# A change to a kernel

A Trainium2 kernel in Tile for eight cores. Each change is traced through the code before it is run; then its result is given, and at the end why.

## The kernel

This version passes the check below.

~~~python
import ml_dtypes
import numpy as np
import concourse.bass as bass
import concourse.tile as tile
from concourse import mybir
from concourse.kernels.custom_comms.mesh import (
    tile_mesh_allgather_device,
    tile_mesh_alltoall_device,
)
F32 = mybir.dt.float32
BF16 = mybir.dt.bfloat16
U16 = mybir.dt.uint16
ACTF = mybir.ActivationFunctionType
ALU = mybir.AluOpType
AX = mybir.AxisListType
GROUP = [list(range(8))]
ALL8 = ("core_a", "core_b", "hbm")
NT = 16
NB = 4
NE = 32
def input_shard_spec():
    return {
        "L0_attn_W_z": (ALL8, None),
        "L0_attn_W_b": (ALL8, None),
        "L0_attn_W_a": (ALL8, None),
        "L0_attn_dt_bias": (ALL8,),
        "L0_attn_A_log": (ALL8,),
    }
def _host_consts():
    i = np.arange(128)
    r = i % 64
    t = np.arange(64)
    same = (i[:, None] // 64) == (i[None, :] // 64)
    ident = np.eye(128, dtype=np.float32)
    idc = (r[:, None] == t[None, :]).astype(np.float32)
    neg = np.where(r[:, None] > t[None, :], -30000.0, 0.0).astype(np.float32)
    tri = (r[:, None] <= t[None, :]).astype(np.float32)
    tribd = (same & (i[:, None] <= i[None, :])).astype(np.float32)
    onesbd = same.astype(np.float32)
    cb = np.concatenate([ident, idc, neg], axis=1).astype(ml_dtypes.bfloat16)
    cf = np.concatenate([ident, onesbd, tribd, tri], axis=1).astype(np.float32)
    ms = []
    for k in range(6):
        s = 1 << k
        m = (
            (r[:, None] // (2 * s) == t[None, :] // (2 * s))
            & (r[:, None] % (2 * s) >= s)
            & (t[None, :] % (2 * s) < s)
        )
        ms.append(m.astype(np.uint16))
    return cb, cf, np.concatenate(ms, axis=1)
def bc(ap, shape):
    return ap.to_broadcast(shape)
def kernel(tc: tile.TileContext, ins: dict, outs: list, dbg=None) -> None:
    nc = tc.nc
    V, S, G, T = nc.vector, nc.scalar, nc.gpsimd, nc.tensor
    x = ins["L0_attn_x"]
    out = outs[0]
    cb_np, cf_np, mk_np = _host_consts()
    cb_d = nc.inline_tensor(cb_np, name="cb_const")
    cf_d = nc.inline_tensor(cf_np, name="cf_const")
    mk_d = nc.inline_tensor(mk_np, name="mk_const")
    with (
        tc.tile_pool(name="const", bufs=1) as cp,
        tc.tile_pool(name="work", bufs=2) as wp,
        tc.tile_pool(name="psw", bufs=6, space=bass.MemoryType.PSUM) as psw,
        tc.tile_pool(name="psc", bufs=2, space=bass.MemoryType.PSUM) as psc,
    ):
        def pw(shape, dt=F32):
            return psw.tile(shape, dt, tag="w", name="w")
        mh = cp.tile([128, 1], F32, name="mh")
        V.memset(mh[:], -0.5)
        def rsqrt(dst, src, eps):
            G.tensor_scalar(dst, src, eps, None, ALU.add)
            G.tensor_tensor(dst, dst, bc(mh[:], list(dst.shape)), ALU.pow)
        xs = cp.tile([128, NT, 256], BF16, name="xs")
        xv = x[0].rearrange("(j p) d -> p j d", p=128)
        for q in range(4):
            nc.sync.dma_start(out=xs[:, 4 * q : 4 * q + 4, :], in_=xv[:, 4 * q : 4 * q + 4, :])
        cb = cp.tile([128, 256], BF16, name="cb")
        nc.scalar.dma_start(out=cb[:], in_=cb_d[:, :])
        cf = cp.tile([128, 448], F32, name="cf")
        nc.scalar.dma_start(out=cf[:], in_=cf_d[:, :])
        mk = cp.tile([128, 6, 64], U16, name="mk")
        nc.scalar.dma_start(out=mk[:].rearrange("p a b -> p (a b)"), in_=mk_d[:, :])
        identb, idc, neg = cb[:, 0:128], cb[:, 128:192], cb[:, 192:256]
        identf, onesbd, tribd, tri = cf[:, 0:128], cf[:, 128:256], cf[:, 256:384], cf[:, 384:448]
        pid = nc.sync.partition_id()
        Wqkv, cw = ins["L0_attn_W_qkv"], ins["L0_attn_conv_w"]
        wqk = cp.tile([128, 256], BF16, name="wqk")
        wv = cp.tile([128, 256], BF16, name="wv")
        cwq = cp.tile([128, 4], BF16, name="cwq")
        cwv = cp.tile([128, 4], BF16, name="cwv")
        nc.sync.dma_start(out=wqk[0:64, :], in_=Wqkv[bass.ds(pid * 64, 64), :])
        nc.sync.dma_start(out=wqk[64:128, :], in_=Wqkv[bass.ds(pid * 64 + 512, 64), :])
        nc.sync.dma_start(out=wv[:], in_=Wqkv[bass.ds(pid * 128 + 1024, 128), :])
        nc.sync.dma_start(out=cwq[0:64, :], in_=cw[bass.ds(pid * 64, 64), 0, :])
        nc.sync.dma_start(out=cwq[64:128, :], in_=cw[bass.ds(pid * 64 + 512, 64), 0, :])
        nc.sync.dma_start(out=cwv[:], in_=cw[bass.ds(pid * 128 + 1024, 128), 0, :])
        wz = cp.tile([128, 256], BF16, name="wz")
        nc.scalar.dma_start(out=wz[:], in_=ins["L0_attn_W_z"][:, :])
        wba = cp.tile([4, 256], BF16, name="wba")
        nc.scalar.dma_start(out=wba[0:2, :], in_=ins["L0_attn_W_b"][:, :])
        nc.scalar.dma_start(out=wba[2:4, :], in_=ins["L0_attn_W_a"][:, :])
        dtA = cp.tile([128, 2, 2], BF16, name="dtA")
        nc.scalar.dma_start(out=dtA[:, 0, :], in_=ins["L0_attn_dt_bias"][:].partition_broadcast(128))
        nc.scalar.dma_start(out=dtA[:, 1, :], in_=ins["L0_attn_A_log"][:].partition_broadcast(128))
        xown = cp.tile([128, 2, 256], BF16, name="xown")
        for j in range(2):
            nc.sync.dma_start(out=xown[:, j, :], in_=x[0, bass.ds(pid * 128 + 1024 * j, 128), :])
        wo_n = cp.tile([128, 2, 1024], BF16, name="wo_n")
        nc.gpsimd.dma_start(out=wo_n[:], in_=ins["L0_attn_W_out"].rearrange("(a p) c -> p a c", p=128))
        nrm = cp.tile([128, 1], BF16, name="nrm")
        for h in range(2):
            nc.gpsimd.dma_start(out=nrm[64 * h : 64 * h + 64, :], in_=ins["L0_attn_norm_weight"][:].unsqueeze(1))
        fnw = cp.tile([128, 2], BF16, name="fnw")
        nc.gpsimd.dma_start(out=fnw[:], in_=ins["L0_ffn_norm_w"][:].rearrange("(k p) -> p k", p=128))
        rw = cp.tile([32, 256], BF16, name="rw")
        nc.gpsimd.dma_start(out=rw[:], in_=ins["L0_ffn_router_w"][:, :])
        w1 = cp.tile([128, NE + 2, 2, 256], BF16, name="w1")
        w2 = cp.tile([128, NE + 2, 256], BF16, name="w2")
        w1v = ins["L0_ffn_w1"].rearrange("e (k p) f -> p e k f", p=128)
        w2v = ins["L0_ffn_w2"].rearrange("e p f -> p e f")
        for q in range(8):
            for k in range(2):
                nc.gpsimd.dma_start(out=w1[:, 4 * q : 4 * q + 4, k, :], in_=w1v[:, 4 * q : 4 * q + 4, k, :])
            nc.gpsimd.dma_start(out=w2[:, 4 * q : 4 * q + 4, :], in_=w2v[:, 4 * q : 4 * q + 4, :])
        for i, nm in enumerate(("L0_ffn_sg", "L0_ffn_su")):
            v = ins[nm].rearrange("(k p) (e f) -> p e k f", p=128, e=2)
            for e in range(2):
                nc.gpsimd.dma_start(out=w1[:, NE + e, :, 128 * i : 128 * i + 128], in_=v[:, e, :, :])
        nc.gpsimd.dma_start(out=w2[:, NE : NE + 2, :], in_=ins["L0_ffn_sd"].rearrange("(e p) f -> p e f", p=128))
        cwf = cp.tile([128, 2, 4], F32, name="cwf")
        V.tensor_copy(cwf[:, 0, :], cwq[:])
        V.tensor_copy(cwf[:, 1, :], cwv[:])
        wsc = cp.tile([128, 2, 4, 256], BF16, name="wsc")
        for i, w in enumerate((wqk, wv)):
            for tap in range(4):
                V.tensor_scalar(wsc[:, i, tap, :], w[:], cwf[:, i, tap : tap + 1], None, ALU.mult)
        WT = cp.tile([128, 2, 4, 256], BF16, name="WT")
        for tap in range(4):
            ps = pw([128, 2, 2, 128], BF16)
            for i in range(2):
                for k in range(2):
                    T.transpose(ps[:, k, i, :], wsc[:, i, tap, 128 * k : 128 * k + 128], identb)
            S.copy(WT[:, :, tap, :], ps[:].rearrange("p k i c -> p k (i c)"))
        ZT = cp.tile([128, 2, 132], BF16, name="ZT")
        ps = pw([128, 2, 132], BF16)
        for k in range(2):
            T.transpose(ps[:, k, 0:128], wz[:, 128 * k : 128 * k + 128], identb)
            T.transpose(ps[:, k, 128:132], wba[:, 128 * k : 128 * k + 128], identb[0:4, 0:4])
        S.copy(ZT[:], ps[:])
        st = cp.tile([128, NT, 6], F32, name="st")
        mv = cp.tile([128, NT, 2], F32, name="mv")
        rs = cp.tile([128, NT], F32, name="rs")
        xn = cp.tile([128, NT, 256], BF16, name="xn")
        xT = cp.tile([128, 2, 2056], BF16, name="xT")
        V.memset(xT[:, :, 0:3], 0.0)
        for q in range(4):
            sl = slice(4 * q, 4 * q + 4)
            for j in range(4 * q, 4 * q + 4):
                V.bn_stats(st[:, j, :], xs[:, j, :])
                V.bn_aggr(mv[:, j, :], st[:, j, :])
            rsqrt(rs[:, sl], mv[:, sl, 1], 1e-5)
            for j in range(4 * q, 4 * q + 4):
                eng = G if j % 2 else V
                eng.tensor_scalar(xn[:, j, :], xs[:, j, :], mv[:, j, 0:1], rs[:, j : j + 1], ALU.subtract, ALU.mult)
            ps = pw([128, 2, 4, 128], BF16)
            for j in range(4):
                for k in range(2):
                    T.transpose(ps[:, k, j, :], xn[:, 4 * q + j, 128 * k : 128 * k + 128], identb)
            S.copy(xT[:, :, 3 + 512 * q : 3 + 512 * q + 512], ps[:].rearrange("p k j t -> p k (j t)"))
        ps = pw([128, NT, 4])
        for j in range(NT):
            for k in range(2):
                T.matmul(ps[:, j, :], lhsT=xT[:, k, 3 + 128 * j : 131 + 128 * j], rhs=ZT[:, k, 128:132],
                         start=(k == 0), stop=(k == 1))
        y4 = cp.tile([128, NT, 4], F32, name="y4")
        V.tensor_copy(y4[:, :, 0:2], ps[:, :, 0:2])
        V.tensor_tensor(y4[:, :, 2:4], ps[:, :, 2:4], bc(dtA[:, 0:1, :], [128, NT, 2]), ALU.add)
        ab = cp.tile([128, NT, 4], F32, name="ab")
        V.scalar_tensor_tensor(ab[:], y4[:], -1.0, y4[:], ALU.mult, ALU.min)
        nA = cp.tile([128, 1, 2], F32, name="nA")
        S.activation(nA[:, 0, :], dtA[:, 1, :], ACTF.Exp)
        S.activation(ab[:], ab[:], ACTF.Exp)
        S.activation(ab[:], ab[:], ACTF.Ln, bias=1.0)
        gg = cp.tile([128, NT, 2], F32, name="gg")
        lb = cp.tile([128, NT, 2], F32, name="lb")
        V.scalar_tensor_tensor(gg[:], y4[:, :, 2:4], 0.0, ab[:, :, 2:4], ALU.max, ALU.add)
        V.scalar_tensor_tensor(gg[:], gg[:], -1.0, bc(nA[:], [128, NT, 2]), ALU.mult, ALU.mult)
        V.scalar_tensor_tensor(lb[:], y4[:, :, 0:2], 0.0, ab[:, :, 0:2], ALU.min, ALU.subtract)
        ps = pw([128, 2, 32])
        ggf = gg[:].rearrange("p a b -> p (a b)")
        T.matmul(ps[:, 0, :], lhsT=tribd, rhs=ggf, start=True, stop=True)
        T.matmul(ps[:, 1, :], lhsT=onesbd, rhs=ggf, start=True, stop=True)
        cc = cp.tile([128, 32], F32, name="cc")
        ex = cp.tile([128, 3, 32], F32, name="ex")
        V.tensor_tensor(cc[:], lb[:].rearrange("p a b -> p (a b)"), ps[:, 0, :], ALU.subtract)
        V.tensor_copy(ex[:, 0:2, :], ps[:])
        V.tensor_tensor(ex[:, 2, :], ex[:, 1, :], cc[:], ALU.add)
        ee = cp.tile([128, 4, 32], F32, name="ee")
        S.activation(ee[:, 0:3, :], ex[:], ACTF.Exp)
        V.tensor_scalar(ee[:, 3, :], ee[:, 0, :], -1.0, None, ALU.mult)
        eG, eGC, eKB, eGn = ee[:, 0, :], ee[:, 1, :], ee[:, 2, :], ee[:, 3, :]
        YI = [[cp.tile([128, 8, 64], BF16, name=f"yi{k}_{b}") for k in range(6)] for b in range(2)]
        for b in range(2):
            for k in range(6):
                G.tensor_copy(YI[b][k][:], bc(idc.unsqueeze(1), [128, 8, 64]))
        Sst = cp.tile([128, NT + 1, 2, 64], BF16, name="Sst")
        V.memset(Sst[0:64, 0, :, :], 0.0)
        yTs = [cp.tile([128, 8, 128], BF16, name=f"yTs{j}") for j in range(2)]
        yR = [cp.tile([128, 8, 128], BF16, name=f"yR{j}") for j in range(2)]
        def tmm(ps, lhsT, rhs, **kw):
            for u in range(8):
                for c in range(2):
                    h = slice(64 * c, 64 * c + 64)
                    T.matmul(ps[h, u, :], lhsT=lhsT(h, u), rhs=rhs(h, u), start=True, stop=True)
        for b in range(NB):
            tok = 512 * b
            us = slice(8 * b, 8 * b + 8)
            par = b % 2
            sqk = wp.tile([128, 4, 2, 64], BF16, name="sqk")
            VK = wp.tile([128, 4, 2, 128], BF16, name="VK")
            KM = wp.tile([128, 4, 2, 128], BF16, name="KM")
            for hf in range(2):
                ps = pw([128, 2, 256])
                for pp in range(2):
                    n = 0
                    for tap in range(4):
                        for k in range(2):
                            c0 = tok + 128 * (2 * hf + pp) + tap
                            T.matmul(ps[:, pp, :], lhsT=xT[:, k, c0 : c0 + 128], rhs=WT[:, k, tap, :],
                                     start=(n == 0), stop=(n == 7))
                            n += 1
                th = wp.tile([128, 2, 256], BF16, name="th")
                S.activation(th[:], ps[:], ACTF.Tanh, scale=0.5)
                V.scalar_tensor_tensor(sqk[:, 2 * hf : 2 * hf + 2].rearrange("p a b c -> p a (b c)"),
                                       th[:, :, 0:128], 1.0, ps[:, :, 0:128], ALU.add, ALU.mult)
                V.scalar_tensor_tensor(VK[:, 2 * hf : 2 * hf + 2, :, 0:64],
                                       th[:, :, 128:256].rearrange("p a (b c) -> p a b c", b=2), 1.0,
                                       ps[:, :, 128:256].rearrange("p a (b c) -> p a b c", b=2), ALU.add, ALU.mult)
            ps = pw([128, 4, 128])
            for p in range(4):
                for k in range(2):
                    c0 = tok + 128 * p + 3
                    T.matmul(ps[:, p, :], lhsT=xT[:, k, c0 : c0 + 128], rhs=ZT[:, k, 0:128],
                             start=(k == 0), stop=(k == 1))
            thz = wp.tile([128, 4, 128], BF16, name="thz")
            zs = wp.tile([128, 8, 64], BF16, name="zs")
            S.activation(thz[:], ps[:], ACTF.Tanh, scale=0.5)
            V.scalar_tensor_tensor(zs[:].rearrange("p a b -> p (a b)"), thz[:].rearrange("p a b -> p (a b)"), 1.0,
                                   ps[:].rearrange("p a b -> p (a b)"), ALU.add, ALU.mult)
            sq = wp.tile([128, 8, 64], F32, name="sq", tag="sq")
            sv = sqk[:].rearrange("p a b c -> p (a b) c")
            G.tensor_tensor(sq[:], sv, sv, ALU.mult)
            ss = wp.tile([128, 8], F32, name="ss")
            V.tensor_reduce(ss[:], sq[:], AX.X, ALU.add)
            rn = wp.tile([128, 8], F32, name="rn")
            rsqrt(rn[:], ss[:], 4e-6)
            kq = wp.tile([128, 4, 2, 64], BF16, name="kq")
            V.tensor_tensor(kq[:].rearrange("p a b c -> p (a b) c"), sv, bc(rn[:].unsqueeze(2), [128, 8, 64]), ALU.mult)
            ps = pw([64, 4, 2, 2, 64], BF16)
            for p in range(4):
                T.transpose(ps[:, p, :, 0, :], kq[:, p, 1, :], identb)
                T.transpose(ps[:, p, :, 1, :], kq[:, p, 0, :], identb)
            kqT = wp.tile([64, 4, 2, 2, 64], BF16, name="kqT")
            S.copy(kqT[:], ps[:])
            trg = wp.tile([128, 8, 64], F32, name="trg")
            G.tensor_tensor(trg[:], bc(tri.unsqueeze(1), [128, 8, 64]), bc(ggf[:, us].unsqueeze(2), [128, 8, 64]), ALU.mult)
            ps = pw([128, 8, 64])
            T.matmul(ps[:], lhsT=onesbd, rhs=trg[:], start=True, stop=False)
            T.matmul(ps[:], lhsT=identf, rhs=bc(cc[:, us].unsqueeze(2), [128, 8, 64]), start=False, stop=False)
            T.matmul(ps[:], lhsT=identb, rhs=bc(neg.unsqueeze(1), [128, 8, 64]), start=False, stop=True)
            D = wp.tile([128, 4, 2, 64], BF16, name="D")
            S.activation(D[:].rearrange("p a b c -> p (a b) c"), ps[:], ACTF.Exp)
            kk = pw([128, 4, 2, 64])
            for p in range(4):
                for c in range(2):
                    T.matmul(kk[64 * c : 64 * c + 64, p, :, :], lhsT=kqT[:, p, c, 0, :], rhs=kqT[:, p, c, :, :],
                             start=True, stop=True)
            LT = wp.tile([128, 4, 2, 64], BF16, name="LT")
            for h in range(2):
                V.scalar_tensor_tensor(LT[:, :, h, :], kk[:, :, 0, :], -1.0, D[:, :, h, :], ALU.mult, ALU.mult)
                V.tensor_tensor(KM[:, :, h, 64:128], kk[:, :, 1, :], D[:, :, h, :], ALU.mult)
            GI = wp.tile([128, 8, 64], BF16, name="GI")
            DG = wp.tile([128, 8, 64], BF16, name="DG")
            idb = bc(idc.unsqueeze(1), [128, 8, 64])
            G.tensor_tensor(GI[:], idb, bc(eGC[:, us].unsqueeze(2), [128, 8, 64]), ALU.mult)
            G.tensor_tensor(DG[:], idb, bc(eG[:, us].unsqueeze(2), [128, 8, 64]), ALU.mult)
            e4n = eGn[:, us].rearrange("p (a h) -> p a h", h=2)
            e4k = eKB[:, us].rearrange("p (a h) -> p a h", h=2)
            for h in range(2):
                G.tensor_tensor(VK[:, :, h, 64:128], kq[:, :, 1, :], bc(e4n[:, :, h : h + 1], [128, 4, 64]), ALU.mult)
                G.tensor_tensor(KM[:, :, h, 0:64], kq[:, :, 1, :], bc(e4k[:, :, h : h + 1], [128, 4, 64]), ALU.mult)
            LTu = LT[:].rearrange("p a b c -> p (a b) c")
            VKu = VK[:].rearrange("p a b c -> p (a b) c")
            KMu = KM[:].rearrange("p a b c -> p (a b) c")
            X = XT = None
            for lv in range(6):
                yi = YI[par][lv]
                ps = pw([128, 8, 64])
                tmm(ps, lambda h, u: LTu[h, u, :], (lambda h, u: idc[h, :]) if X is None else (lambda h, u: X[h, u, :]))
                V.copy_predicated(yi[:], bc(mk[:, lv : lv + 1, :], [128, 8, 64]), ps[:])
                ps = pw([128, 8, 64])
                tmm(ps, lambda h, u: yi[h, u, :], (lambda h, u: idc[h, :]) if XT is None else (lambda h, u: XT[h, u, :]))
                XTn = wp.tile([128, 8, 64], BF16, name="XT")
                S.copy(XTn[:], ps[:])
                if lv == 0:
                    X = yi
                elif lv < 5:
                    ps = pw([128, 8, 64])
                    tmm(ps, lambda h, u: XT[h, u, :], lambda h, u: yi[h, u, :])
                    Xn = wp.tile([128, 8, 64], BF16, name="X")
                    (V.tensor_copy if lv % 2 else S.copy)(Xn[:], ps[:])
                    X = Xn
                XT = XTn
            UW = wp.tile([128, 8, 128], BF16, name="UW")
            AT = wp.tile([128, 8, 64], BF16, name="AT")
            QW = wp.tile([128, 8, 64], BF16, name="QW")
            for g in range(2):
                ps = pw([128, 4, 128])
                for u in range(4):
                    for c in range(2):
                        h = slice(64 * c, 64 * c + 64)
                        T.matmul(ps[h, u, :], lhsT=XT[h, 4 * g + u, :], rhs=VKu[h, 4 * g + u, :], start=True, stop=True)
                (V.tensor_copy if g else S.copy)(UW[:, 4 * g : 4 * g + 4, :], ps[:])
            for g in range(2):
                ps = pw([128, 4, 128])
                gs = slice(4 * g, 4 * g + 4)
                for u in range(4):
                    U = 4 * g + u
                    for c in range(2):
                        h = slice(64 * c, 64 * c + 64)
                        T.matmul(ps[h, u, :], lhsT=UW[h, U, 64:128], rhs=KMu[h, U, :], start=True, stop=False, skip_group_check=True)
                        T.matmul(ps[h, u, 64:128], lhsT=kq[h, U // 2, 0, :], rhs=DG[h, U, :], start=False, stop=True, skip_group_check=True)
                V.tensor_tensor(AT[:, gs, :], ps[:, :, 0:64], GI[:, gs, :], ALU.add)
                S.copy(QW[:, gs, :], ps[:, :, 64:128])
            for p in range(4):
                for c in range(2):
                    a = slice(64 * c, 64 * c + 64)
                    o = slice(64 - 64 * c, 128 - 64 * c)
                    cps = psc.tile([128, 2, 64], F32, tag="c", name="c")
                    for h in range(2):
                        T.matmul(cps[o, h, :], lhsT=KMu[a, 2 * p + h, 0:64], rhs=UW[a, 2 * p + h, 0:64],
                                 start=(h == 0), stop=False, skip_group_check=True)
                    for h in range(2):
                        T.matmul(cps[o, h, :], lhsT=AT[a, 2 * p + h, :], rhs=Sst[a, 4 * b + p, h, :],
                                 start=False, stop=(h == 1), skip_group_check=True)
                    V.tensor_copy(Sst[o, 4 * b + p + c, :, :], cps[o, :, :])
            ps = pw([128, 8, 64])
            for u in range(8):
                for c in range(2):
                    h = slice(64 * c, 64 * c + 64)
                    T.matmul(ps[h, u, :], lhsT=KMu[h, u, 64:128], rhs=UW[h, u, 0:64], start=True, stop=False)
                    T.matmul(ps[h, u, :], lhsT=QW[h, u, :], rhs=Sst[h, 4 * b + u // 2, u % 2, :], start=False, stop=True)
            so = wp.tile([128, 8, 64], F32, name="so", tag="sq")
            S.activation(so[:], ps[:], ACTF.Square)
            sr = wp.tile([128, 8], F32, name="sr")
            V.tensor_reduce(sr[:], so[:], AX.X, ALU.add)
            rr = wp.tile([128, 8], F32, name="rr")
            rsqrt(rr[:], sr[:], 0.016384)
            zr = wp.tile([128, 8, 64], BF16, name="zr")
            G.tensor_tensor(zr[:], zs[:], bc(rr[:].unsqueeze(2), [128, 8, 64]), ALU.mult)
            yy = wp.tile([128, 4, 128], BF16, name="yy")
            V.tensor_tensor(yy[:].rearrange("p a (b c) -> p (a b) c", b=2), ps[:], zr[:], ALU.mult)
            ps = pw([128, 4, 128], BF16)
            for p in range(4):
                T.transpose(ps[:, p, :], yy[:, p, :], identb)
            S.copy(yTs[b // 2][:, 4 * (b % 2) : 4 * (b % 2) + 4, :], ps[:])
            if dbg is not None and b == 0:
                for nm, t in (("ee", ee), ("D", D), ("LT", LT), ("XT", XT), ("UW", UW), ("AT", AT), ("QW", QW), ("yy", yy), ("kq", kq), ("VK", VK), ("Sst", Sst[:, 0:4])):
                    dbg(nm, t)
            if b % 2 == 1:
                tile_mesh_alltoall_device(tc, yR[b // 2][:], yTs[b // 2][:], replica_groups=GROUP)
        nrf = cp.tile([128, 1], F32, name="nrf")
        V.tensor_scalar(nrf[:], nrm[:], 4.0, None, ALU.mult)
        fnf = cp.tile([128, 2], F32, name="fnf")
        V.tensor_copy(fnf[:], fnw[:])
        WO = cp.tile([128, 8, 256], BF16, name="WO")
        for q in range(2):
            ps = pw([128, 4, 2, 128], BF16)
            for c in range(4):
                for a in range(2):
                    T.transpose(ps[:, c, a, :], wo_n[:, a, 128 * (4 * q + c) : 128 * (4 * q + c) + 128], identb)
            S.activation(WO[:, 4 * q : 4 * q + 4, :], ps[:].rearrange("p c a o -> p c (a o)"), ACTF.Copy, scale=nrf[:, 0:1])
        RT = cp.tile([128, 2, 32], BF16, name="RT")
        ps = pw([128, 2, 32], BF16)
        for k in range(2):
            T.transpose(ps[:, k, :], rw[:, 128 * k : 128 * k + 128], identb[0:32, 0:32])
        S.copy(RT[:], ps[:])
        hT = cp.tile([128, 2, 256], BF16, name="hT")
        wT = cp.tile([32, 256], BF16, name="wT")
        base = cp.tile([128, 2, 256], F32, name="base")
        for j in range(2):
            ps = pw([128, 256])
            for s in range(8):
                T.matmul(ps[:], lhsT=yR[j][:, s, :], rhs=WO[:, s, :], start=(s == 0), stop=(s == 7))
            x1 = wp.tile([128, 256], F32, name="x1")
            V.tensor_tensor(x1[:], ps[:], xown[:, j, :], ALU.add)
            s6 = wp.tile([128, 6], F32, name="s6")
            m2 = wp.tile([128, 2], F32, name="m2")
            V.bn_stats(s6[:], x1[:])
            V.bn_aggr(m2[:], s6[:])
            r1 = wp.tile([128, 4], F32, name="r1")
            rsqrt(r1[:, 0:1], m2[:, 1:2], 1e-5)
            V.tensor_scalar(r1[:, 1:2], r1[:, 0:1], r1[:, 0:1], m2[:, 1:2], ALU.mult, ALU.mult)
            rsqrt(r1[:, 2:3], r1[:, 1:2], 1e-6)
            h0 = wp.tile([128, 256], F32, name="h0")
            V.tensor_scalar(h0[:], x1[:], m2[:, 0:1], r1[:, 0:1], ALU.subtract, ALU.mult)
            G.tensor_tensor(base[:, j, :], x1[:], h0[:], ALU.add)
            fl = wp.tile([128, 256], BF16, name="fl")
            V.tensor_scalar(fl[:], h0[:], r1[:, 2:3], None, ALU.mult)
            ps = pw([128, 2, 128], BF16)
            for k in range(2):
                T.transpose(ps[:, k, :], fl[:, 128 * k : 128 * k + 128], identb)
            for k in range(2):
                V.tensor_scalar(hT[:, k, 128 * j : 128 * j + 128], ps[:, k, :], fnf[:, k : k + 1], None, ALU.mult)
            ps = pw([128, 32])
            for k in range(2):
                T.matmul(ps[:], lhsT=hT[:, k, 128 * j : 128 * j + 128], rhs=RT[:, k, :], start=(k == 0), stop=(k == 1))
            lg = wp.tile([128, 32], F32, name="lg")
            V.tensor_copy(lg[:], ps[:])
            m8 = wp.tile([128, 8], F32, name="m8")
            V.max(m8[:], lg[:])
            nm = wp.tile([128, 1], F32, name="nm")
            V.tensor_scalar(nm[:], m8[:, 0:1], -1.0, None, ALU.mult)
            er = wp.tile([128, 32], F32, name="er")
            S.activation(er[:], lg[:], ACTF.Exp, bias=nm[:, 0:1])
            em = wp.tile([128, 32], F32, name="em")
            V.scalar_tensor_tensor(em[:], lg[:], m8[:, 3:4], er[:], ALU.is_ge, ALU.mult)
            sm = wp.tile([128, 1], F32, name="sm")
            V.tensor_reduce(sm[:], em[:], AX.X, ALU.add)
            V.reciprocal(sm[:], sm[:])
            wt = wp.tile([128, 32], BF16, name="wt")
            V.tensor_scalar(wt[:], em[:], sm[:, 0:1], None, ALU.mult)
            ps = pw([32, 128], BF16)
            T.transpose(ps[:], wt[:], identb)
            V.tensor_copy(wT[:, 128 * j : 128 * j + 128], ps[:])
            if dbg is not None:
                dbg(f"x1_{j}", x1)
                dbg(f"wt_{j}", wt)
        acc = psc.tile([128, 2, 256], F32, tag="c", name="acc")
        NG = (NE + 2) // 2
        for g in range(NG):
            gp = pw([128, 2, 256])
            up = pw([128, 2, 256])
            for e in range(2):
                for k in range(2):
                    T.matmul(gp[:, e, :], lhsT=w1[:, 2 * g + e, k, 0:128], rhs=hT[:, k, :], start=(k == 0), stop=(k == 1))
                for k in range(2):
                    T.matmul(up[:, e, :], lhsT=w1[:, 2 * g + e, k, 128:256], rhs=hT[:, k, :], start=(k == 0), stop=(k == 1))
            sg = wp.tile([128, 2, 256], BF16, name="sg")
            S.activation(sg[:], gp[:], ACTF.Silu)
            ac = wp.tile([128, 2, 256], BF16, name="ac")
            if g < NE // 2:
                wbp = pw([128, 2, 256])
                for e in range(2):
                    T.matmul(wbp[:, e, :], lhsT=bc(identb[0:32, 2 * g + e : 2 * g + e + 1], [32, 128]), rhs=wT[:], start=True, stop=True)
                wb = wp.tile([128, 2, 256], BF16, name="wb")
                S.copy(wb[:], wbp[:])
                us_ = wp.tile([128, 2, 256], BF16, name="us_")
                V.tensor_tensor(us_[:], up[:], sg[:], ALU.mult)
                V.tensor_tensor(ac[:], us_[:], wb[:], ALU.mult)
            else:
                V.tensor_tensor(ac[:], up[:], sg[:], ALU.mult)
            for e in range(2):
                for j in range(2):
                    T.matmul(acc[:, j, :], lhsT=ac[:, e, 128 * j : 128 * j + 128], rhs=w2[:, 2 * g + e, :],
                             start=(g == 0 and e == 0 and j == 0), stop=(g == NG - 1 and e == 1), skip_group_check=True)
        fo = cp.tile([128, 2, 256], BF16, name="fo")
        V.tensor_tensor(fo[:], acc[:], base[:], ALU.add)
        ev = cp.tile([128, 8, 512], BF16, name="ev")
        tile_mesh_allgather_device(tc, ev[:], fo[:].rearrange("p a b -> p (a b)"), "R p f -> S p R f", replica_groups=GROUP)
        for j in range(2):
            nc.sync.dma_start(out=out[0, 1024 * j : 1024 * j + 1024, :].rearrange("(r p) d -> p r d", p=128),
                              in_=ev[:, :, 256 * j : 256 * j + 256])
~~~

## The check

Each version is built for the chip and then run in the instruction-level simulator with its race detector on. The run must end, and the outputs must be finite and agree with the reference within bounds. A version can fail by a data race, a semaphore race, a deadlock, NaN or inf, wrong values, a read of memory that it has not written, or a refusal by the build. The simulator fills memory that was never written with NaN and refuses most reads of bytes that still belong to an earlier tile. Tile gives a tile its slot at its first write; tiles of one tag take their slots in the order in which the code first writes them, while other ready work may be reordered; a deadlock over slots is found when the kernel is built.

## Change 1, to the kernel above

~~~diff
--- before.py
+++ after.py
@@ -63,77 +63,83 @@
     with (
         tc.tile_pool(name="const", bufs=1) as cp,
         tc.tile_pool(name="work", bufs=2) as wp,
-        tc.tile_pool(name="psw", bufs=6, space=bass.MemoryType.PSUM) as psw,
-        tc.tile_pool(name="psc", bufs=2, space=bass.MemoryType.PSUM) as psc,
+        tc.tile_pool(name="keep", bufs=4) as kp,
+        tc.tile_pool(name="psp", bufs=2, space=bass.MemoryType.PSUM) as psp,
+        tc.tile_pool(name="pss", bufs=3, space=bass.MemoryType.PSUM) as pss,
+        tc.tile_pool(name="pso", bufs=1, space=bass.MemoryType.PSUM) as pso,
+        tc.tile_pool(name="psc", bufs=1, space=bass.MemoryType.PSUM) as psc,
+        tc.tile_pool(name="psa", bufs=1, space=bass.MemoryType.PSUM) as psa,
     ):
         def pw(shape, dt=F32):
-            return psw.tile(shape, dt, tag="w", name="w")
+            return psp.tile(shape, dt, tag="p", name="p")
+        def pS(shape, dt=F32):
+            return pss.tile(shape, dt, tag="s", name="s")
+        def pO(shape, dt=F32):
+            return pso.tile(shape, dt, tag="o", name="o")
         mh = cp.tile([128, 1], F32, name="mh")
         V.memset(mh[:], -0.5)
         def rsqrt(dst, src, eps):
             G.tensor_scalar(dst, src, eps, None, ALU.add)
             G.tensor_tensor(dst, dst, bc(mh[:], list(dst.shape)), ALU.pow)
-        xs = cp.tile([128, NT, 256], BF16, name="xs")
+        xs = cp.tile([128, NT, 256], BF16, name="xs", tag="big8")
         xv = x[0].rearrange("(j p) d -> p j d", p=128)
         for q in range(4):
             nc.sync.dma_start(out=xs[:, 4 * q : 4 * q + 4, :], in_=xv[:, 4 * q : 4 * q + 4, :])
-        cb = cp.tile([128, 256], BF16, name="cb")
-        nc.scalar.dma_start(out=cb[:], in_=cb_d[:, :])
-        cf = cp.tile([128, 448], F32, name="cf")
-        nc.scalar.dma_start(out=cf[:], in_=cf_d[:, :])
-        mk = cp.tile([128, 6, 64], U16, name="mk")
-        nc.scalar.dma_start(out=mk[:].rearrange("p a b -> p (a b)"), in_=mk_d[:, :])
-        identb, idc, neg = cb[:, 0:128], cb[:, 128:192], cb[:, 192:256]
-        identf, onesbd, tribd, tri = cf[:, 0:128], cf[:, 128:256], cf[:, 256:384], cf[:, 384:448]
-        pid = nc.sync.partition_id()
+        pid = nc.scalar.partition_id()
         Wqkv, cw = ins["L0_attn_W_qkv"], ins["L0_attn_conv_w"]
         wqk = cp.tile([128, 256], BF16, name="wqk")
         wv = cp.tile([128, 256], BF16, name="wv")
         cwq = cp.tile([128, 4], BF16, name="cwq")
         cwv = cp.tile([128, 4], BF16, name="cwv")
-        nc.sync.dma_start(out=wqk[0:64, :], in_=Wqkv[bass.ds(pid * 64, 64), :])
-        nc.sync.dma_start(out=wqk[64:128, :], in_=Wqkv[bass.ds(pid * 64 + 512, 64), :])
-        nc.sync.dma_start(out=wv[:], in_=Wqkv[bass.ds(pid * 128 + 1024, 128), :])
-        nc.sync.dma_start(out=cwq[0:64, :], in_=cw[bass.ds(pid * 64, 64), 0, :])
-        nc.sync.dma_start(out=cwq[64:128, :], in_=cw[bass.ds(pid * 64 + 512, 64), 0, :])
-        nc.sync.dma_start(out=cwv[:], in_=cw[bass.ds(pid * 128 + 1024, 128), 0, :])
+        cb = cp.tile([128, 256], BF16, name="cb")
+        nc.scalar.dma_start(out=wqk[0:64, :], in_=Wqkv[bass.ds(pid * 64, 64), :])
+        nc.scalar.dma_start(out=wqk[64:128, :], in_=Wqkv[bass.ds(pid * 64 + 512, 64), :])
+        nc.scalar.dma_start(out=cwq[0:64, :], in_=cw[bass.ds(pid * 64, 64), 0, :])
+        nc.scalar.dma_start(out=cwq[64:128, :], in_=cw[bass.ds(pid * 64 + 512, 64), 0, :])
+        nc.scalar.dma_start(out=wv[:], in_=Wqkv[bass.ds(pid * 128 + 1024, 128), :])
+        nc.scalar.dma_start(out=cwv[:], in_=cw[bass.ds(pid * 128 + 1024, 128), 0, :])
+        nc.gpsimd.dma_start(out=cb[:], in_=cb_d[:, :])
         wz = cp.tile([128, 256], BF16, name="wz")
-        nc.scalar.dma_start(out=wz[:], in_=ins["L0_attn_W_z"][:, :])
+        nc.gpsimd.dma_start(out=wz[:], in_=ins["L0_attn_W_z"][:, :])
         wba = cp.tile([4, 256], BF16, name="wba")
-        nc.scalar.dma_start(out=wba[0:2, :], in_=ins["L0_attn_W_b"][:, :])
-        nc.scalar.dma_start(out=wba[2:4, :], in_=ins["L0_attn_W_a"][:, :])
+        nc.gpsimd.dma_start(out=wba[0:2, :], in_=ins["L0_attn_W_b"][:, :])
+        nc.gpsimd.dma_start(out=wba[2:4, :], in_=ins["L0_attn_W_a"][:, :])
+        cf = cp.tile([128, 448], F32, name="cf")
+        nc.sync.dma_start(out=cf[:], in_=cf_d[:, :])
+        mk = cp.tile([128, 6, 64], U16, name="mk")
+        nc.sync.dma_start(out=mk[:].rearrange("p a b -> p (a b)"), in_=mk_d[:, :])
+        identb, idc, neg = cb[:, 0:128], cb[:, 128:192], cb[:, 192:256]
+        identf, onesbd, tribd, tri = cf[:, 0:128], cf[:, 128:256], cf[:, 256:384], cf[:, 384:448]
         dtA = cp.tile([128, 2, 2], BF16, name="dtA")
-        nc.scalar.dma_start(out=dtA[:, 0, :], in_=ins["L0_attn_dt_bias"][:].partition_broadcast(128))
-        nc.scalar.dma_start(out=dtA[:, 1, :], in_=ins["L0_attn_A_log"][:].partition_broadcast(128))
+        nc.sync.dma_start(out=dtA[:, 0, :], in_=ins["L0_attn_dt_bias"][:].partition_broadcast(128))
+        nc.sync.dma_start(out=dtA[:, 1, :], in_=ins["L0_attn_A_log"][:].partition_broadcast(128))
+        nrm = cp.tile([128, 1], BF16, name="nrm")
+        for h in range(2):
+            nc.sync.dma_start(out=nrm[64 * h : 64 * h + 64, :], in_=ins["L0_attn_norm_weight"][:].unsqueeze(1))
+        fnw = cp.tile([128, 2], BF16, name="fnw")
+        nc.sync.dma_start(out=fnw[:], in_=ins["L0_ffn_norm_w"][:].rearrange("(k p) -> p k", p=128))
+        rw = cp.tile([32, 256], BF16, name="rw")
+        nc.sync.dma_start(out=rw[:], in_=ins["L0_ffn_router_w"][:, :])
         xown = cp.tile([128, 2, 256], BF16, name="xown")
         for j in range(2):
-            nc.sync.dma_start(out=xown[:, j, :], in_=x[0, bass.ds(pid * 128 + 1024 * j, 128), :])
-        wo_n = cp.tile([128, 2, 1024], BF16, name="wo_n")
-        nc.gpsimd.dma_start(out=wo_n[:], in_=ins["L0_attn_W_out"].rearrange("(a p) c -> p a c", p=128))
-        nrm = cp.tile([128, 1], BF16, name="nrm")
-        for h in range(2):
-            nc.gpsimd.dma_start(out=nrm[64 * h : 64 * h + 64, :], in_=ins["L0_attn_norm_weight"][:].unsqueeze(1))
-        fnw = cp.tile([128, 2], BF16, name="fnw")
-        nc.gpsimd.dma_start(out=fnw[:], in_=ins["L0_ffn_norm_w"][:].rearrange("(k p) -> p k", p=128))
-        rw = cp.tile([32, 256], BF16, name="rw")
-        nc.gpsimd.dma_start(out=rw[:], in_=ins["L0_ffn_router_w"][:, :])
+            nc.scalar.dma_start(out=xown[:, j, :], in_=x[0, bass.ds(pid * 128 + 1024 * j, 128), :])
         w1 = cp.tile([128, NE + 2, 2, 256], BF16, name="w1")
         w2 = cp.tile([128, NE + 2, 256], BF16, name="w2")
-        w1v = ins["L0_ffn_w1"].rearrange("e (k p) f -> p e k f", p=128)
+        w1v = ins["L0_ffn_w1"].rearrange("e (k p) f -> p (e k) f", p=128)
+        w1f = w1[:].rearrange("p e k f -> p (e k) f")
         w2v = ins["L0_ffn_w2"].rearrange("e p f -> p e f")
-        for q in range(8):
-            for k in range(2):
-                nc.gpsimd.dma_start(out=w1[:, 4 * q : 4 * q + 4, k, :], in_=w1v[:, 4 * q : 4 * q + 4, k, :])
-            nc.gpsimd.dma_start(out=w2[:, 4 * q : 4 * q + 4, :], in_=w2v[:, 4 * q : 4 * q + 4, :])
+        for q in range(4):
+            nc.sync.dma_start(out=w1f[:, 16 * q : 16 * q + 16, :], in_=w1v[:, 16 * q : 16 * q + 16, :])
+            nc.sync.dma_start(out=w2[:, 8 * q : 8 * q + 8, :], in_=w2v[:, 8 * q : 8 * q + 8, :])
         for i, nm in enumerate(("L0_ffn_sg", "L0_ffn_su")):
             v = ins[nm].rearrange("(k p) (e f) -> p e k f", p=128, e=2)
             for e in range(2):
-                nc.gpsimd.dma_start(out=w1[:, NE + e, :, 128 * i : 128 * i + 128], in_=v[:, e, :, :])
-        nc.gpsimd.dma_start(out=w2[:, NE : NE + 2, :], in_=ins["L0_ffn_sd"].rearrange("(e p) f -> p e f", p=128))
+                nc.sync.dma_start(out=w1[:, NE + e, :, 128 * i : 128 * i + 128], in_=v[:, e, :, :])
+        nc.sync.dma_start(out=w2[:, NE : NE + 2, :], in_=ins["L0_ffn_sd"].rearrange("(e p) f -> p e f", p=128))
         cwf = cp.tile([128, 2, 4], F32, name="cwf")
         V.tensor_copy(cwf[:, 0, :], cwq[:])
         V.tensor_copy(cwf[:, 1, :], cwv[:])
-        wsc = cp.tile([128, 2, 4, 256], BF16, name="wsc")
+        wsc = cp.tile([128, 2, 4, 256], BF16, name="wsc", tag="big4")
         for i, w in enumerate((wqk, wv)):
             for tap in range(4):
                 V.tensor_scalar(wsc[:, i, tap, :], w[:], cwf[:, i, tap : tap + 1], None, ALU.mult)
@@ -153,7 +159,7 @@
         st = cp.tile([128, NT, 6], F32, name="st")
         mv = cp.tile([128, NT, 2], F32, name="mv")
         rs = cp.tile([128, NT], F32, name="rs")
-        xn = cp.tile([128, NT, 256], BF16, name="xn")
+        nb = cp.tile([128, NT], F32, name="nb")
         xT = cp.tile([128, 2, 2056], BF16, name="xT")
         V.memset(xT[:, :, 0:3], 0.0)
         for q in range(4):
@@ -162,13 +168,16 @@
                 V.bn_stats(st[:, j, :], xs[:, j, :])
                 V.bn_aggr(mv[:, j, :], st[:, j, :])
             rsqrt(rs[:, sl], mv[:, sl, 1], 1e-5)
+            V.scalar_tensor_tensor(nb[:, sl], mv[:, sl, 0], -1.0, rs[:, sl], ALU.mult, ALU.mult)
             for j in range(4 * q, 4 * q + 4):
-                eng = G if j % 2 else V
-                eng.tensor_scalar(xn[:, j, :], xs[:, j, :], mv[:, j, 0:1], rs[:, j : j + 1], ALU.subtract, ALU.mult)
+                if j % 2 == 0:
+                    V.tensor_scalar(xs[:, j, :], xs[:, j, :], mv[:, j, 0:1], rs[:, j : j + 1], ALU.subtract, ALU.mult)
+                else:
+                    S.activation(xs[:, j, :], xs[:, j, :], ACTF.Identity, bias=nb[:, j : j + 1], scale=rs[:, j : j + 1])
             ps = pw([128, 2, 4, 128], BF16)
             for j in range(4):
                 for k in range(2):
-                    T.transpose(ps[:, k, j, :], xn[:, 4 * q + j, 128 * k : 128 * k + 128], identb)
+                    T.transpose(ps[:, k, j, :], xs[:, 4 * q + j, 128 * k : 128 * k + 128], identb)
             S.copy(xT[:, :, 3 + 512 * q : 3 + 512 * q + 512], ps[:].rearrange("p k j t -> p k (j t)"))
         ps = pw([128, NT, 4])
         for j in range(NT):
@@ -215,13 +224,14 @@
                 for c in range(2):
                     h = slice(64 * c, 64 * c + 64)
                     T.matmul(ps[h, u, :], lhsT=lhsT(h, u), rhs=rhs(h, u), start=True, stop=True)
-        for b in range(NB):
+        st8 = {}
+        def prep(b):
             tok = 512 * b
             us = slice(8 * b, 8 * b + 8)
             par = b % 2
             sqk = wp.tile([128, 4, 2, 64], BF16, name="sqk")
-            VK = wp.tile([128, 4, 2, 128], BF16, name="VK")
-            KM = wp.tile([128, 4, 2, 128], BF16, name="KM")
+            VK = kp.tile([128, 4, 2, 128], BF16, name="VK")
+            KM = kp.tile([128, 4, 2, 128], BF16, name="KM")
             for hf in range(2):
                 ps = pw([128, 2, 256])
                 for pp in range(2):
@@ -246,7 +256,7 @@
                     T.matmul(ps[:, p, :], lhsT=xT[:, k, c0 : c0 + 128], rhs=ZT[:, k, 0:128],
                              start=(k == 0), stop=(k == 1))
             thz = wp.tile([128, 4, 128], BF16, name="thz")
-            zs = wp.tile([128, 8, 64], BF16, name="zs")
+            zs = kp.tile([128, 8, 64], BF16, name="zs")
             S.activation(thz[:], ps[:], ACTF.Tanh, scale=0.5)
             V.scalar_tensor_tensor(zs[:].rearrange("p a b -> p (a b)"), thz[:].rearrange("p a b -> p (a b)"), 1.0,
                                    ps[:].rearrange("p a b -> p (a b)"), ALU.add, ALU.mult)
@@ -257,7 +267,7 @@
             V.tensor_reduce(ss[:], sq[:], AX.X, ALU.add)
             rn = wp.tile([128, 8], F32, name="rn")
             rsqrt(rn[:], ss[:], 4e-6)
-            kq = wp.tile([128, 4, 2, 64], BF16, name="kq")
+            kq = kp.tile([128, 4, 2, 64], BF16, name="kq")
             V.tensor_tensor(kq[:].rearrange("p a b c -> p (a b) c"), sv, bc(rn[:].unsqueeze(2), [128, 8, 64]), ALU.mult)
             ps = pw([64, 4, 2, 2, 64], BF16)
             for p in range(4):
@@ -278,12 +288,12 @@
                 for c in range(2):
                     T.matmul(kk[64 * c : 64 * c + 64, p, :, :], lhsT=kqT[:, p, c, 0, :], rhs=kqT[:, p, c, :, :],
                              start=True, stop=True)
-            LT = wp.tile([128, 4, 2, 64], BF16, name="LT")
+            LT = kp.tile([128, 4, 2, 64], BF16, name="LT")
             for h in range(2):
                 V.scalar_tensor_tensor(LT[:, :, h, :], kk[:, :, 0, :], -1.0, D[:, :, h, :], ALU.mult, ALU.mult)
                 V.tensor_tensor(KM[:, :, h, 64:128], kk[:, :, 1, :], D[:, :, h, :], ALU.mult)
-            GI = wp.tile([128, 8, 64], BF16, name="GI")
-            DG = wp.tile([128, 8, 64], BF16, name="DG")
+            GI = kp.tile([128, 8, 64], BF16, name="GI")
+            DG = kp.tile([128, 8, 64], BF16, name="DG")
             idb = bc(idc.unsqueeze(1), [128, 8, 64])
             G.tensor_tensor(GI[:], idb, bc(eGC[:, us].unsqueeze(2), [128, 8, 64]), ALU.mult)
             G.tensor_tensor(DG[:], idb, bc(eG[:, us].unsqueeze(2), [128, 8, 64]), ALU.mult)
@@ -292,40 +302,52 @@
             for h in range(2):
                 G.tensor_tensor(VK[:, :, h, 64:128], kq[:, :, 1, :], bc(e4n[:, :, h : h + 1], [128, 4, 64]), ALU.mult)
                 G.tensor_tensor(KM[:, :, h, 0:64], kq[:, :, 1, :], bc(e4k[:, :, h : h + 1], [128, 4, 64]), ALU.mult)
-            LTu = LT[:].rearrange("p a b c -> p (a b) c")
+            st8[b] = dict(VK=VK, KM=KM, kq=kq, zs=zs, GI=GI, DG=DG, LT=LT)
+        def solve(bs):
+            X = {b: None for b in bs}
+            XT = {b: None for b in bs}
+            for lv in range(6):
+                for b in bs:
+                    yi = YI[b % 2][lv]
+                    LTu = st8[b]["LT"][:].rearrange("p a b c -> p (a b) c")
+                    x_, xt_ = X[b], XT[b]
+                    ps = pS([128, 8, 64])
+                    tmm(ps, lambda h, u: LTu[h, u, :], (lambda h, u: idc[h, :]) if x_ is None else (lambda h, u: x_[h, u, :]))
+                    V.copy_predicated(yi[:], bc(mk[:, lv : lv + 1, :], [128, 8, 64]), ps[:])
+                for b in bs:
+                    yi = YI[b % 2][lv]
+                    x_, xt_ = X[b], XT[b]
+                    ps = pS([128, 8, 64])
+                    tmm(ps, lambda h, u: yi[h, u, :], (lambda h, u: idc[h, :]) if xt_ is None else (lambda h, u: xt_[h, u, :]))
+                    XTn = (kp if lv == 5 else wp).tile([128, 8, 64], BF16, name="XTf" if lv == 5 else f"XT{b % 2}")
+                    S.copy(XTn[:], ps[:])
+                    if lv == 0:
+                        X[b] = yi
+                    elif lv < 5:
+                        ps = pS([128, 8, 64])
+                        tmm(ps, lambda h, u: xt_[h, u, :], lambda h, u: yi[h, u, :])
+                        Xn = wp.tile([128, 8, 64], BF16, name=f"X{b % 2}")
+                        (V.tensor_copy if lv % 2 else S.copy)(Xn[:], ps[:])
+                        X[b] = Xn
+                    XT[b] = XTn
+            for b in bs:
+                st8[b]["XT"] = XT[b]
+        def post(b):
+            VK, KM, kq, zs, GI, DG, XT = (st8[b][n] for n in ("VK", "KM", "kq", "zs", "GI", "DG", "XT"))
             VKu = VK[:].rearrange("p a b c -> p (a b) c")
             KMu = KM[:].rearrange("p a b c -> p (a b) c")
-            X = XT = None
-            for lv in range(6):
-                yi = YI[par][lv]
-                ps = pw([128, 8, 64])
-                tmm(ps, lambda h, u: LTu[h, u, :], (lambda h, u: idc[h, :]) if X is None else (lambda h, u: X[h, u, :]))
-                V.copy_predicated(yi[:], bc(mk[:, lv : lv + 1, :], [128, 8, 64]), ps[:])
-                ps = pw([128, 8, 64])
-                tmm(ps, lambda h, u: yi[h, u, :], (lambda h, u: idc[h, :]) if XT is None else (lambda h, u: XT[h, u, :]))
-                XTn = wp.tile([128, 8, 64], BF16, name="XT")
-                S.copy(XTn[:], ps[:])
-                if lv == 0:
-                    X = yi
-                elif lv < 5:
-                    ps = pw([128, 8, 64])
-                    tmm(ps, lambda h, u: XT[h, u, :], lambda h, u: yi[h, u, :])
-                    Xn = wp.tile([128, 8, 64], BF16, name="X")
-                    (V.tensor_copy if lv % 2 else S.copy)(Xn[:], ps[:])
-                    X = Xn
-                XT = XTn
             UW = wp.tile([128, 8, 128], BF16, name="UW")
             AT = wp.tile([128, 8, 64], BF16, name="AT")
             QW = wp.tile([128, 8, 64], BF16, name="QW")
             for g in range(2):
-                ps = pw([128, 4, 128])
+                ps = pO([128, 4, 128])
                 for u in range(4):
                     for c in range(2):
                         h = slice(64 * c, 64 * c + 64)
                         T.matmul(ps[h, u, :], lhsT=XT[h, 4 * g + u, :], rhs=VKu[h, 4 * g + u, :], start=True, stop=True)
                 (V.tensor_copy if g else S.copy)(UW[:, 4 * g : 4 * g + 4, :], ps[:])
             for g in range(2):
-                ps = pw([128, 4, 128])
+                ps = pO([128, 4, 128])
                 gs = slice(4 * g, 4 * g + 4)
                 for u in range(4):
                     U = 4 * g + u
@@ -347,7 +369,7 @@
                         T.matmul(cps[o, h, :], lhsT=AT[a, 2 * p + h, :], rhs=Sst[a, 4 * b + p, h, :],
                                  start=False, stop=(h == 1), skip_group_check=True)
                     V.tensor_copy(Sst[o, 4 * b + p + c, :, :], cps[o, :, :])
-            ps = pw([128, 8, 64])
+            ps = pO([128, 8, 64])
             for u in range(8):
                 for c in range(2):
                     h = slice(64 * c, 64 * c + 64)
@@ -363,15 +385,19 @@
             G.tensor_tensor(zr[:], zs[:], bc(rr[:].unsqueeze(2), [128, 8, 64]), ALU.mult)
             yy = wp.tile([128, 4, 128], BF16, name="yy")
             V.tensor_tensor(yy[:].rearrange("p a (b c) -> p (a b) c", b=2), ps[:], zr[:], ALU.mult)
-            ps = pw([128, 4, 128], BF16)
+            ps = pO([128, 4, 128], BF16)
             for p in range(4):
                 T.transpose(ps[:, p, :], yy[:, p, :], identb)
             S.copy(yTs[b // 2][:, 4 * (b % 2) : 4 * (b % 2) + 4, :], ps[:])
             if dbg is not None and b == 0:
-                for nm, t in (("ee", ee), ("D", D), ("LT", LT), ("XT", XT), ("UW", UW), ("AT", AT), ("QW", QW), ("yy", yy), ("kq", kq), ("VK", VK), ("Sst", Sst[:, 0:4])):
+                for nm, t in (("ee", ee), ("LT", st8[b]["LT"]), ("XT", XT), ("UW", UW), ("AT", AT), ("QW", QW), ("yy", yy), ("kq", kq), ("VK", VK), ("Sst", Sst[:, 0:4])):
                     dbg(nm, t)
             if b % 2 == 1:
                 tile_mesh_alltoall_device(tc, yR[b // 2][:], yTs[b // 2][:], replica_groups=GROUP)
+        prep(0)
+        prep(1)
+        wo_n = cp.tile([128, 2, 1024], BF16, name="wo_n", tag="big4")
+        nc.sync.dma_start(out=wo_n[:], in_=ins["L0_attn_W_out"].rearrange("(a p) c -> p a c", p=128))
         nrf = cp.tile([128, 1], F32, name="nrf")
         V.tensor_scalar(nrf[:], nrm[:], 4.0, None, ALU.mult)
         fnf = cp.tile([128, 2], F32, name="fnf")
@@ -388,6 +414,14 @@
         for k in range(2):
             T.transpose(ps[:, k, :], rw[:, 128 * k : 128 * k + 128], identb[0:32, 0:32])
         S.copy(RT[:], ps[:])
+        solve([0, 1])
+        prep(2)
+        prep(3)
+        post(0)
+        post(1)
+        solve([2, 3])
+        post(2)
+        post(3)
         hT = cp.tile([128, 2, 256], BF16, name="hT")
         wT = cp.tile([32, 256], BF16, name="wT")
         base = cp.tile([128, 2, 256], F32, name="base")
@@ -395,7 +429,7 @@
             ps = pw([128, 256])
             for s in range(8):
                 T.matmul(ps[:], lhsT=yR[j][:, s, :], rhs=WO[:, s, :], start=(s == 0), stop=(s == 7))
-            x1 = wp.tile([128, 256], F32, name="x1")
+            x1 = wp.tile([128, 256], F32, name="x1", tag="sq")
             V.tensor_tensor(x1[:], ps[:], xown[:, j, :], ALU.add)
             s6 = wp.tile([128, 6], F32, name="s6")
             m2 = wp.tile([128, 2], F32, name="m2")
@@ -405,7 +439,7 @@
             rsqrt(r1[:, 0:1], m2[:, 1:2], 1e-5)
             V.tensor_scalar(r1[:, 1:2], r1[:, 0:1], r1[:, 0:1], m2[:, 1:2], ALU.mult, ALU.mult)
             rsqrt(r1[:, 2:3], r1[:, 1:2], 1e-6)
-            h0 = wp.tile([128, 256], F32, name="h0")
+            h0 = wp.tile([128, 256], F32, name="h0", tag="trg")
             V.tensor_scalar(h0[:], x1[:], m2[:, 0:1], r1[:, 0:1], ALU.subtract, ALU.mult)
             G.tensor_tensor(base[:, j, :], x1[:], h0[:], ALU.add)
             fl = wp.tile([128, 256], BF16, name="fl")
@@ -439,26 +473,26 @@
             if dbg is not None:
                 dbg(f"x1_{j}", x1)
                 dbg(f"wt_{j}", wt)
-        acc = psc.tile([128, 2, 256], F32, tag="c", name="acc")
+        acc = psa.tile([128, 2, 256], F32, tag="a", name="acc")
         NG = (NE + 2) // 2
         for g in range(NG):
-            gp = pw([128, 2, 256])
+            gp = pS([128, 2, 256])
             up = pw([128, 2, 256])
             for e in range(2):
                 for k in range(2):
                     T.matmul(gp[:, e, :], lhsT=w1[:, 2 * g + e, k, 0:128], rhs=hT[:, k, :], start=(k == 0), stop=(k == 1))
                 for k in range(2):
                     T.matmul(up[:, e, :], lhsT=w1[:, 2 * g + e, k, 128:256], rhs=hT[:, k, :], start=(k == 0), stop=(k == 1))
-            sg = wp.tile([128, 2, 256], BF16, name="sg")
+            sg = wp.tile([128, 2, 256], BF16, name="sg", tag="th")
             S.activation(sg[:], gp[:], ACTF.Silu)
-            ac = wp.tile([128, 2, 256], BF16, name="ac")
+            ac = wp.tile([128, 2, 256], BF16, name="ac", tag="yy")
             if g < NE // 2:
                 wbp = pw([128, 2, 256])
                 for e in range(2):
                     T.matmul(wbp[:, e, :], lhsT=bc(identb[0:32, 2 * g + e : 2 * g + e + 1], [32, 128]), rhs=wT[:], start=True, stop=True)
-                wb = wp.tile([128, 2, 256], BF16, name="wb")
+                wb = wp.tile([128, 2, 256], BF16, name="wb", tag="zr")
                 S.copy(wb[:], wbp[:])
-                us_ = wp.tile([128, 2, 256], BF16, name="us_")
+                us_ = wp.tile([128, 2, 256], BF16, name="us_", tag="thz")
                 V.tensor_tensor(us_[:], up[:], sg[:], ALU.mult)
                 V.tensor_tensor(ac[:], us_[:], wb[:], ALU.mult)
             else:
@@ -469,7 +503,7 @@
                              start=(g == 0 and e == 0 and j == 0), stop=(g == NG - 1 and e == 1), skip_group_check=True)
         fo = cp.tile([128, 2, 256], BF16, name="fo")
         V.tensor_tensor(fo[:], acc[:], base[:], ALU.add)
-        ev = cp.tile([128, 8, 512], BF16, name="ev")
+        ev = cp.tile([128, 8, 512], BF16, name="ev", tag="big8")
         tile_mesh_allgather_device(tc, ev[:], fo[:].rearrange("p a b -> p (a b)"), "R p f -> S p R f", replica_groups=GROUP)
         for j in range(2):
             nc.sync.dma_start(out=out[0, 1024 * j : 1024 * j + 1024, :].rearrange("(r p) d -> p r d", p=128),
~~~

### Trace

1. The diff in order.
 - Pools: `psw` 6 + `psc` 2 become `psp` 2, `pss` 3, `pso` 1, `psc` 1, `psa` 1; a new SBUF pool `keep` has 4 buffers.
 - Loads: `xs` takes tag `big8`; `pid` moves to the scalar queue; constants and weights change queues; `w1` loads through a merged `(e k)` view; `wsc` takes tag `big4`.
 - Normalisation: `xn` goes, `xs` is rewritten in place, `nb` is new, and odd `j` runs on ScalarE.
 - Main loop: split into `prep`, `solve`, `post`; VK, KM, zs, kq, LT, GI, DG and the final XT move to `keep`; `wo_n` loads late.
 - Tail: tags `sq`, `trg`, `th`, `yy`, `zr`, `thz` are reused; `acc` moves to `psa`; `ev` takes tag `big8`.

2. PSUM space: 2+3+1+1+1 = 8 banks, and each tile is at most 2 KiB: [128,8,64] fp32 is 2048 bytes, [128,2,4,128] bf16 is 2048. The Trainium skill's PSUM page gives 8 banks of 2 KiB. It fits exactly.

3. SBUF space, bytes per partition.
 - `const`: `big8` 8192; the small inputs about 6816; w1 34816 and w2 17408; `big4` 4096, WT 4096, ZT 544; xT 8224; statistics and gates about 2500; YI 12288; Sst 4352; yTs and yR 8192; WO 4096; the tail tiles about 4800. Total about 120,400.
 - `keep`: (2048+2048+6·1024)·4 = 40,960.
 - `work`: about 21,760·2 = 43,520.
 - The sum is about 204,900 against about 208 KiB. The old version adds to about 211,000, so the demand falls. Any staging inside the mesh calls is not printed, but it is unchanged.

4. Does a register cross engines? `pid = nc.scalar.partition_id()`, and each of its uses (wqk, cwq, wv, cwv, both `xown`) is `nc.scalar.dma_start`. None is left on sync.

5. Do the loads moved from gpsimd to sync lose a cast? The tiles are BF16. Old sync and scalar loads already copy x, W_qkv, W_z and others into BF16 tiles without a cast. The dtypes of w1, w2, the router and the norm weights are not printed; `setup_float32` leaves a small doubt, although other inputs from the same draw evidently arrive as 2-byte data.

6. The view `"e (k p) f -> p (e k) f"`: with 256×256 experts the k stride is 32768 and the e stride 65536 = 2·32768, so (e k) merges into one step. q=0 covers rows 0..15 (experts 0..7), and q=3 covers 48..63 (24..31). `w1f` is contiguous: row 2e+k at 256 elements. Experts 32 and 33 come from sg and su; w2 is covered by 4·8+2. All 34 are written. Per DMA, 128·16 runs over 16 engines is 128 descriptors each, far below 65,535.

7. Normalisation in place. For odd j the activation gives rs·x + nb, with `nb` = (mean·−1)·rs, which equals (x−mean)·rs. `bn_stats` reads xs[:, j] before the rewrite, and Tile orders that write-after-read. For even j input and output are the same addresses, so each VectorE port reads the element it replaces; the skill's overlap warning concerns a shifted overlap. The transposes read `xs` after both. The slice q=0 writes nb[0:4], q=3 writes nb[12:16]. Identity is a filler function in every table set.

8. `big4`: wo_n waits for the WT transposes that read wsc. Those need wqk and wv from the scalar queue and cb from gpsimd; nothing of theirs is behind wo_n on sync. Sync's earlier DMAs wait on no compute. No cycle follows.

9. `big8`: could a peer write `ev` while this core still reads xs? The peer's `fo` needs its second all-to-all, which needs this core's yTs[1], written in post(3) after xT, hence after every xs read. The local slot is given at ev's first write, after xs is released. The collective's internals are not printed, but causality covers the bytes.

10. `solve` by hand, bs=[0,1]. lv 0: first products take pss slots 0 and 1, and `copy_predicated` drains each. Then b=0 takes slot 2 for XT0; X[0]=yi. b=1 reuses a drained slot. lv 1: X is yi, xt_ is the lv 0 XT; the third product reads the old `xt_`, as the old code read XT before `XT = XTn`. X0 and XT0 have two buffers; the lv 2 XT needs the lv 0 XT released, whose readers are the two products of lv 1. lv 5 writes `XTf` in `keep`, with no X update. The lambdas are called inside `tmm` at once, so late binding does no harm.

11. Does the second solve read stale YI? Pair (0,2) shares YI[0]. Masked positions are overwritten, and the others hold the identity, as in the alternate-b reuse before. solve([2,3]) comes after the last readers of the first pass.

12. `keep` slots: each tag gets four tiles, one per b, so none waits. Names set the tags: the twelve `yi{k}_{b}` tiles live together in a bufs=1 pool in the passing code. Every name `post` uses comes from `st8` or the outer scope; `us`, `tok` and `par` are not used there.

13. One-slot `pso`: UW g=0 is drained by S.copy, g=1 by V.tensor_copy, then two AT/QW tiles, then the output tile, read by Square and by the yy product, then the transposes, which need yy, after which the output tile has no reader left. No tile waits for a later one. `psc`: cps is copied to Sst before the next pair; `start=(h == 0)` clears the bits of both quadrants of `o`, so h=1 overwrites.

14. `psp` with two slots. In prep, D's tile is drained by Exp before kk needs more. The WO tiles wait for wo_n and delay prep(2), but the DMA completes. In the expert loop, up and wbp hold both slots; wbp is freed by `S.copy`, up by `us_`, which needs gp from `pss`. At g=16 there is no wbp. The single `acc` starts once and has its own bank.

15. Work tags: sq runs sq0..sq3, so0..so3, x1; each earlier tile's last reader precedes without needing a later one. h0 on `trg`, sg on `th`, ac on `yy`, wb on `zr` and us_ on `thz` fit and are wholly written before reading.

16. Weighing: no fault was found. The riskiest new access is `ev` over xs, closed by the dependence of every peer's `fo` on this core's second all-to-all; the remaining doubts are the unprinted dtypes and collective internals. The forecast is that the version passes.

Verdict before the run: it passes the check (chance of passing: 83 in 100).

### Result

The version passed the check.

## Why change 1 passed

A near version deadlocked:

~~~text
concourse.bass_interp.DeadlockException: Deadlock detected!
Tile wsc_181 (needed by I-182, InstTensorScalarPtr from kernel.py::147) is waiting for a slot of tag 'big4' of pool 'const' (bufs=1); all of that tag's slots are held by wo_n_158.
If the tiles on a line above must be live at the same time, raise bufs= for their tag or give some of them another tag.
Core 0, ins I-192, InstMatmult from kernel.py::153 deadlocked waiting for instruction I-182, InstTensorScalarPtr from kernel.py::147 to complete in instruction I-192
Core 0, ins I-193, InstMatmult from kernel.py::153 deadlocked waiting for instruction I-182, InstTensorScalarPtr from kernel.py::147 to complete in instruction I-193
[cut]
~~~

From that version to this one:

~~~diff
--- before.py
+++ after.py
@@ -121,6 +121,4 @@
         rw = cp.tile([32, 256], BF16, name="rw")
         nc.sync.dma_start(out=rw[:], in_=ins["L0_ffn_router_w"][:, :])
-        wo_n = cp.tile([128, 2, 1024], BF16, name="wo_n", tag="big4")
-        nc.sync.dma_start(out=wo_n[:], in_=ins["L0_attn_W_out"].rearrange("(a p) c -> p a c", p=128))
         xown = cp.tile([128, 2, 256], BF16, name="xown")
         for j in range(2):
@@ -399,12 +397,6 @@
         prep(0)
         prep(1)
-        solve([0, 1])
-        prep(2)
-        prep(3)
-        post(0)
-        post(1)
-        solve([2, 3])
-        post(2)
-        post(3)
+        wo_n = cp.tile([128, 2, 1024], BF16, name="wo_n", tag="big4")
+        nc.sync.dma_start(out=wo_n[:], in_=ins["L0_attn_W_out"].rearrange("(a p) c -> p a c", p=128))
         nrf = cp.tile([128, 1], F32, name="nrf")
         V.tensor_scalar(nrf[:], nrm[:], 4.0, None, ALU.mult)
@@ -423,4 +415,12 @@
             T.transpose(ps[:, k, :], rw[:, 128 * k : 128 * k + 128], identb[0:32, 0:32])
         S.copy(RT[:], ps[:])
+        solve([0, 1])
+        prep(2)
+        prep(3)
+        post(0)
+        post(1)
+        solve([2, 3])
+        post(2)
+        post(3)
         hT = cp.tile([128, 2, 256], BF16, name="hT")
         wT = cp.tile([32, 256], BF16, name="wT")
~~~

Tag `big4` is in pool `const` with `bufs=1`, so `wsc` and `wo_n` take turns in one slot. By the stated rule, the slot goes to whichever is first written first in code. Here the scaling loop `V.tensor_scalar(wsc[:, i, tap, :], ...)` and the WT transposes stand before `wo_n`, whose load comes after `prep(1)`. `wo_n` therefore waits only for transposes whose inputs come from the scalar and gpsimd queues, and nothing that produces `wsc` waits for `wo_n`.

The near version wrote `wo_n` right after the `rw` load, above the `wsc` loop. Its message says `wsc_181` waits for `big4` and that `wo_n_158` holds it. `wo_n` is released only after the `T.transpose(ps[:, c, a, :], wo_n...` readers, which come far later in code. Those write tiles of tag `p`, first written in code order after the WT tiles, and the WT tiles need `wsc`. The cycle closes: the I-192 and I-193 matmuls wait for I-182. The message names the held slot and these waits; the leg through tag `p` is read from the code. Removing that early load and placing it after `prep(1)` breaks the cycle. In the original kernel both tiles had their own slots.

The trace in hindsight. The forecast was right. Step 8 decided it: `wo_n` waits for the transposes that read `wsc`, and nothing those need sits behind it on sync. It left unsaid that the order of first writes makes this so. Recounted: `const` about 120,400, `keep` 40,960 and `work` 43,520 bytes, about 204,900 together, and eight PSUM banks. Step 5 rested on unprinted dtypes and step 9 on unprinted collective internals; the pass in the simulator settles that the moved loads were accepted by the build and that `ev` over `xs` raised no race there. A run on a chip: not run.

To carry over. When two tiles are put on one tag of a `bufs=1` pool to save space, check that the first one's last reader can run before the second one's first write in code order; an early prefetch of a tile read late takes the slot from the tile needed first.
